# Row-half split of the probability transposes in the window attention, with the PSUM evacuation and semaphore counts that go with it

A Trainium2 kernel in raw Bass, reviewed for correctness before it was run.

## The reference

~~~python
import numpy as np
import jax
import jax.numpy as jnp
def _softmax(x, axis=-1):
    return jax.nn.softmax(x, axis=axis)
def _gelu(x):
    return jax.nn.gelu(x, approximate=True)
def _silu(x):
    return jax.nn.silu(x)
def _sigmoid(x):
    return jax.nn.sigmoid(x)
def _layernorm(x, axis=-1, eps=1e-05):
    m = jnp.mean(x, axis=axis, keepdims=True)
    v = jnp.var(x, axis=axis, keepdims=True)
    return (x - m) / jnp.sqrt(v + eps)
def _scatter_add(tgt, idx, src, axis=0):
    return tgt.at[idx].add(src)
def _segment_sum(src, seg, n):
    return jax.ops.segment_sum(src, seg, n)
kernel_name = 'mk_flamingo_gated_d1_seqx_r4_2e12b6'
def setup_inputs(seed: int=0):
    np.random.seed(seed)
    _w = jnp.asarray
    def _rec_inputs():
        import jax
        import jax.numpy as jnp
        _rk = jax.random.key(seed)
        x = -0.0002928 + 1 * jax.random.normal(jax.random.fold_in(_rk, 1), (2, 512, 256), jnp.float32)
        _lenS = 512 - jax.random.randint(jax.random.fold_in(_rk, 7), (2,), 0, max(1, 512 // 4) + 1, jnp.int32)
        _lenS2 = 1024 - jax.random.randint(jax.random.fold_in(_rk, 8), (2,), 0, max(1, 1024 // 4) + 1, jnp.int32)
        _ctx_1024P = jax.random.normal(jax.random.fold_in(_rk, 11), (2, 16, 256), jnp.float32)
        _ctx_1024c = jax.random.dirichlet(jax.random.fold_in(_rk, 511), 0.3 * jnp.ones((16,), jnp.float32), (2, 1024))
        _ctx_1024t = jnp.einsum('bsk,bkd->bsd', _ctx_1024c, _ctx_1024P)
        _ctx_1024t = _ctx_1024t * jax.lax.rsqrt(jnp.mean(jnp.square(_ctx_1024t)) + 1e-12) * 0.953939
        ctx_1024 = -1.39393e-06 + 0.999914 * (_ctx_1024t + 0.3 * jax.random.normal(jax.random.fold_in(_rk, 611), (2, 1024, 256), jnp.float32))
        _validS = jnp.arange(512)[None, :] < _lenS[:, None]
        _validS2 = jnp.arange(1024)[None, :] < _lenS2[:, None]
        _causal = jnp.tril(jnp.ones((512, 512), dtype=bool))
        mask_BxSxS2_bk1 = jnp.broadcast_to(_validS2[:, None, :], (2, 512, 1024))
        _g = jax.random.normal(jax.random.fold_in(_rk, 9001), (2, 1), jnp.float32)
        _g = jnp.sign(_g) * jnp.maximum(jnp.abs(_g), 1.0) + (_g == 0) * 1.0
        g_xattn = _g[0]
        g_ffn = _g[1]
        return (x, ctx_1024, mask_BxSxS2_bk1, g_xattn, g_ffn)
    x, ctx_1024, mask_BxSxS2_bk1, g_xattn, g_ffn = _rec_inputs()
    def _L0_xattn_setup():
        import jax, jax.numpy as jnp
        import numpy as np
        DIM = 256
        HEADS = 16
        DIM_HEAD = 64
        INNER = HEADS * DIM_HEAD
        B, N = (2, 512)
        key = jax.random.key(seed)
        ks = jax.random.split(key, 8)
        q = jax.random.normal(ks[0], (B, N, DIM), dtype=jnp.float32)
        k = jax.random.normal(ks[1], (B, N, DIM), dtype=jnp.float32)
        v = jax.random.normal(ks[2], (B, N, DIM), dtype=jnp.float32)
        causal = jnp.triu(jnp.ones((N, N), dtype=jnp.bool_), k=1)
        mask = jnp.broadcast_to(causal, (B, N, N))
        s = 0.02
        Wq = jax.random.normal(ks[3], (DIM, INNER), dtype=jnp.float32) * s
        Wk = jax.random.normal(ks[4], (DIM, INNER), dtype=jnp.float32) * s
        Wv = jax.random.normal(ks[5], (DIM, INNER), dtype=jnp.float32) * s
        Wo = jax.random.normal(ks[6], (INNER, DIM), dtype=jnp.float32) * s
        bo = jnp.zeros((DIM,), dtype=jnp.float32)
        return {'q': q, 'k': k, 'v': v, 'mask': mask, 'Wq': Wq, 'Wk': Wk, 'Wv': Wv, 'Wo': Wo, 'bo': bo}
    _L0_xattn_all = _L0_xattn_setup()
    _L0_xattn_in = {k: v for k, v in _L0_xattn_all.items() if k in ('Wq', 'Wk', 'Wv', 'Wo', 'bo')}
    del _L0_xattn_all
    def _L0_ffn_setup():
        import jax, jax.numpy as jnp
        import numpy as np
        H = 256
        I = 256
        E = 8
        key = jax.random.key(seed)
        ks = jax.random.split(key, 8)
        s = 0.02
        x = jax.random.normal(ks[0], (4, 512, H), dtype=jnp.float32)
        Wg = jax.random.normal(ks[1], (H, E), dtype=jnp.float32) * s
        bg = jnp.zeros((E,), dtype=jnp.float32)
        W1 = jax.random.normal(ks[2], (E, H, I), dtype=jnp.float32) * s
        b1 = jnp.zeros((E, I), dtype=jnp.float32)
        W2 = jax.random.normal(ks[3], (E, I, H), dtype=jnp.float32) * s
        b2 = jnp.zeros((E, H), dtype=jnp.float32)
        return {'x': x, 'Wg': Wg, 'bg': bg, 'W1': W1, 'b1': b1, 'W2': W2, 'b2': b2}
    _L0_ffn_all = _L0_ffn_setup()
    _L0_ffn_in = {k: v for k, v in _L0_ffn_all.items() if k in ('Wg', 'bg', 'W1', 'b1', 'W2', 'b2')}
    del _L0_ffn_all
    return {'x': x, 'ctx_1024': ctx_1024, 'mask_BxSxS2_bk1': mask_BxSxS2_bk1, 'g_xattn': g_xattn, 'g_ffn': g_ffn, 'L0_xattn_Wq': _L0_xattn_in['Wq'], 'L0_xattn_Wk': _L0_xattn_in['Wk'], 'L0_xattn_Wv': _L0_xattn_in['Wv'], 'L0_xattn_Wo': _L0_xattn_in['Wo'], 'L0_xattn_bo': _L0_xattn_in['bo'], 'L0_ffn_Wg': _L0_ffn_in['Wg'], 'L0_ffn_bg': _L0_ffn_in['bg'], 'L0_ffn_W1': _L0_ffn_in['W1'], 'L0_ffn_b1': _L0_ffn_in['b1'], 'L0_ffn_W2': _L0_ffn_in['W2'], 'L0_ffn_b2': _L0_ffn_in['b2']}
def reference(x, ctx_1024, mask_BxSxS2_bk1, g_xattn, g_ffn, L0_xattn_Wq, L0_xattn_Wk, L0_xattn_Wv, L0_xattn_Wo, L0_xattn_bo, L0_ffn_Wg, L0_ffn_bg, L0_ffn_W1, L0_ffn_b1, L0_ffn_W2, L0_ffn_b2):
    import jax
    import jax.numpy as jnp
    def _L0_xattn_ref(q, k, v, mask, Wq, Wk, Wv, Wo, bo):
        import jax, jax.numpy as jnp
        import numpy as np
        DIM = 256
        HEADS = 16
        DIM_HEAD = 64
        INNER = HEADS * DIM_HEAD
        B, N = (2, 512)
        h, d = (HEADS, DIM_HEAD)
        scale = d ** (-0.5)
        b, n, _ = q.shape
        def heads_split(x):
            return x.reshape(b, -1, h, d).transpose(0, 2, 1, 3)
        qh = heads_split(q @ Wq)
        kh = heads_split(k @ Wk)
        vh = heads_split(v @ Wv)
        dots = jnp.einsum('bhid,bhjd->bhij', qh, kh) * scale
        mask_value = -jnp.finfo(dots.dtype).max
        dots = jnp.where(mask[:, None, :, :], mask_value, dots)
        attn = jax.nn.softmax(dots, axis=-1)
        out = jnp.einsum('bhij,bhjd->bhid', attn, vh)
        out = out.transpose(0, 2, 1, 3).reshape(b, n, h * d)
        out = out @ Wo + bo
        return out
    def _L0_ffn_ref(x, Wg, bg, W1, b1, W2, b2):
        import jax, jax.numpy as jnp
        import numpy as np
        H = 256
        I = 256
        E = 8
        B, S, Hd = x.shape
        xf = x.reshape(-1, Hd)
        logits = xf @ Wg + bg
        gates = jax.nn.softmax(logits, axis=-1)
        idx = jnp.argmax(gates, axis=-1)
        h = jax.nn.gelu(jnp.einsum('th,ehi->tei', xf, W1) + b1, approximate=False)
        y = jnp.einsum('tei,eih->teh', h, W2) + b2
        out = jnp.take_along_axis(y, idx[:, None, None], axis=1)[:, 0, :]
        return out.reshape(B, S, Hd)
    x = x + jnp.tanh(g_xattn[0]) * _L0_xattn_ref(_layernorm(x, axis=-1), ctx_1024, ctx_1024, mask_BxSxS2_bk1, L0_xattn_Wq, L0_xattn_Wk, L0_xattn_Wv, L0_xattn_Wo, L0_xattn_bo)
    x = x + jnp.tanh(g_ffn[0]) * _L0_ffn_ref(_layernorm(x, axis=-1), L0_ffn_Wg, L0_ffn_bg, L0_ffn_W1, L0_ffn_b1, L0_ffn_W2, L0_ffn_b2)
    return x
_drawn_inputs = setup_inputs
def setup_inputs(seed=0):
    import zlib
    import numpy as np
    out = dict(_drawn_inputs(seed))
    spreads = {'L0_xattn_bo': (0.0, 0.1),
     'L0_ffn_bg': (0.0, 0.1),
     'L0_ffn_b1': (0.0, 0.476),
     'L0_ffn_b2': (0.0, 0.1)}
    factors = {'L0_xattn_Wq': 7.689, 'L0_xattn_Wk': 7.007}
    for name, (base, spread) in spreads.items():
        noise = np.random.default_rng([zlib.crc32(name.encode()), seed]).standard_normal(out[name].shape)
        drawn = base * np.exp(spread * noise) if base else spread * noise
        out[name] = jnp.asarray(drawn.astype(out[name].dtype))
    for name, factor in factors.items():
        out[name] = (out[name] * factor).astype(out[name].dtype)
    return out
~~~

## The kernel before

This version passed the check below.

Parts that the change does not touch are left out, as marked.

~~~python
from contextlib import ExitStack
import math
import concourse.bass as bass
from concourse import mybir
ALU = mybir.AluOpType
ACT = mybir.ActivationFunctionType
AX = mybir.AxisListType
F32 = mybir.dt.float32
BF16 = mybir.dt.bfloat16
I32 = mybir.dt.int32
U8 = mybir.dt.uint8
U16 = mybir.dt.uint16
P = 128
EPS = 1e-5
class Visit:
    def __init__(self, sem, kind):
        self.s_ctx = sem(f"s_ctx_{kind}")
        self.ctxT_ps = sem(f"ctxT_ps_{kind}")
        self.ctxT_ready = sem(f"ctxT_ready_{kind}")
        self.k_ps = sem(f"k_ps_{kind}")
        self.k_act = sem(f"k_act_{kind}")
        self.k_dve = sem(f"k_dve_{kind}")
# ... lines 23 to 51 left out
class Route:
    def __init__(self, sb, b, qt, e):
        def part(name, shape, dt=F32):
            return sb(f"{name}{b}", shape, dt)
        self.lmax = part("lmax", [P, qt])
# ... lines 57 to 65 left out
def flamingo_kernel(nc, x, ctx_in, mask, g_xattn, g_ffn, wq, wk, wv, wo, bo, wg, bg, w1, b1, w2, b2, out):
    B, N, D = x.shape
    S = ctx_in.shape[1]
    INNER = wq.shape[1]
    DH = 64
    H = INNER // DH
    E, _, I = w1.shape
    SCALE = DH ** -0.5
    BIG = 3.3e38
    LARGEST = 3.4e38
    DC = D // P
    IC = I // P
    QT = N // P
    TT = B * QT
    T = B * N
    CK = 256
    KT = CK // P
    NC = S // CK
    KB = 32
    NB = S // KB
    WB = 5
    WK = WB * KB
    M = INNER // P
    PER = 2 * M
    KU = M // 2
    VU = KT * INNER // 512
    AHEAD = 2
    PB = 4
    CH = T // P
    STEPS = CH - 2
    NV = 8
    RW = D + 4
    MEAN, VAR, RSTD, TOKEN = D, D + 1, D + 2, D + 3
    NOWHERE = T
    sorted_rows = nc.dram_tensor("sorted_rows", [E * CH * P, RW], F32, kind="Internal").ap()
    with ExitStack() as stack:
        def sb(name, shape, dt=F32):
            return stack.enter_context(nc.sbuf_tensor(name, shape, dt))
        def sem(name):
            return stack.enter_context(nc.semaphore(name))
# ... lines 106 to 165 left out
        lsum = sb("lsum", [P, QT, H])
        r_col = sb("r_col", [P, PB, 2, 2])
        negm_run = sb("negm_run", [P, QT, H])
        l_run = sb("l_run", [P, QT, H])
# ... lines 170 to 178 left out
        xn2 = wq_sb[:].rearrange("p c n -> p (c n)").rearrange("p (t d) -> p t d", d=D)
        b1_rows = probs[0:E, PB - 1, 0, 0, :]
        first_w = sb("first_w", [P, E])
        ROUTED = ((0, QT), (QT, QT // 2), (QT + QT // 2, QT // 2))
        routes = [Route(sb, r, tiles, E) for r, (_, tiles) in enumerate(ROUTED)]
        over_rows = sb("over_rows", [1, E])
        over_fills = sb("over_fills", [1, E, STEPS])
# ... lines 186 to 201 left out
        s_bank = [stack.enter_context(nc.psum_tensor(f"s_bank{i}", [P, 2, 512], F32)) for i in range(2)]
        t_bank = stack.enter_context(nc.psum_tensor("t_bank", [P, 2, 512], F32))
        o_bank = stack.enter_context(nc.psum_tensor("o_bank", [P, 2, 512], F32))
        bank = [pair[:, i] for pair in (s_bank[0], s_bank[1], t_bank, o_bank) for i in range(2)]
        s_x = [None] + [sem(f"s_x{b}") for b in range(1, B)]
        s_x_tile = [sem(f"s_x_tile{q}") for q in range(QT)]
# ... lines 208 to 273 left out
        empty_ready = sem("empty_ready")
        s_out = sem("s_out")
        left_zero = sem("left_zero")
        head_rows = [slice(r * DH, (r + 1) * DH) for r in range(2)]
        def hT_bank(p):
            return bank[2 + p % 2]
        V_ORDER = (0, 2, 3, 1)
        def xt2_bank(tt):
            return bank[4][:, (tt % 2) * D:(tt % 2 + 1) * D]
        def k_dst(u):
            return k_sb[:, 2 * u - 2:2 * u, :].rearrange("p m k -> p (m k)"), bank[u % 4]
        def v_dst(v):
            half = INNER // 512
            return v_sb[:, v // half, (v % half) * 512:(v % half + 1) * 512], bank[4 + v]
        WIDE = P
        LEFT = WK - WIDE
        JOBS = M
        HALF = N // 2
        def unit_of(u):
            job, a = u // 2, u % 2
            return 2 * (job // 2) + a, job % 2
        pT_flat = pT[:].rearrange("p a h k n -> p (a h k n)")
        wide_pT = pT_flat[:, 0:4 * HALF].rearrange("p (a h n) -> p a h n", a=2, h=2)
        left_pT = pT_flat[:, 4 * HALF:5 * HALF]
        left_probs = pT_flat[:, 5 * HALF:7 * HALF].rearrange("p (s i r) -> p s i r", s=PB // 2, i=2)
        window_probs = probs[:].rearrange("p s i h k -> p s (i h k)")[:, :, 0:6 * WIDE]
        def window_part(u, i, h):
            at = 3 * WIDE * i + WK * h
            return window_probs[:, u % PB, at:at + WK]
        def window_wide(u):
            return window_probs[:, u % PB, :].rearrange("p (n k) -> p n k", n=4)[:, :, 0:WIDE]
        def window_left(u):
            return window_probs[:, u % PB, :].rearrange("p (i k) -> p i k", i=2)[:, :, WIDE:2 * WK - WIDE]\
                .rearrange("p i (h k) -> p i h k", h=2)
        wide_keys = (slice(0, WIDE), slice(LEFT, WK))
        left_keys = (slice(WIDE, WK), slice(0, LEFT))
        def window_k_dst(u):
            return k_sb[:, 2 * u - 2:2 * u, 0:WK], bank[u % 4].rearrange("p (m k) -> p m k", m=2)[:, :, 0:WK]
        LAST = NB - WB
        def wk_cols(u):
            return slice((u - 1) * 2 * P, u * 2 * P)
        def early_k_bank(u):
            return bank[6 if u == KU else u]
        def early_k_dst(u):
            return k_sb[:, 2 * u - 2:2 * u, 0:WK], early_k_bank(u).rearrange("p (m k) -> p m k", m=2)[:, :, 0:WK]
        def window_v_dst(v):
            return v_sb[:, 0, v * 512:(v + 1) * 512], bank[(4, 6)[v]]
        v_left = v_sb[:, 1, 0:INNER // 2].rearrange("p (g h d) -> p g h d", h=2, d=DH)
        left_rows = [slice(s * LEFT, (s + 1) * LEFT) for s in range(4)]
        def left_v_dst(s):
            return v_left[left_rows[s], :, s % 2, :], bank[7][left_rows[s], 0:256].rearrange("p (g d) -> p g d", d=DH)
        def o_dst(slot, u):
            return oT[:, slot, u // 2, (u % 2) * CK:(u % 2 + 1) * CK], bank[6 + u % 2][:, 0:CK]
# ... lines 327 to 445 left out
        def _(pool):
            nc.gpsimd.memset(ident[:], 0.0).then_inc(pool_step, 1)
            nc.gpsimd.memset(eps[:], EPS).then_inc(ident_ready, 1)
            nc.gpsimd.memset(ones[:], 1.0).then_inc(ident_ready, 1)
# ... lines 450 to 594 left out
        def _(act):
# ... lines 596 to 611 left out
            def take_xt2(tt):
                act.wait_ge(xt2_ps, tt + 1)
                nc.scalar.copy(xnT[:, :, tt * P:(tt + 1) * P],
                               xt2_bank(tt).rearrange("p (c n) -> p c n", c=DC)).then_inc(xt2_sb, 1)
            def take_early_k(u):
                act.wait_ge(early_k_ps, u)
                nc.scalar.copy(*early_k_dst(u)).then_inc(early_k, 1)
            for t in range(QT):
                act.wait_ge(first_var, t + 1)
                nc.scalar.activation(std[:, t:t + 1], rows[:, t, VAR:VAR + 1], ACT.Sqrt, bias=eps[:]).then_inc(first_std, 1)
                if t == 1:
                    act.wait_ge(early_ctxT_ps, 1)
                    nc.scalar.copy(ctxT[:, :, 0:WK], bank[7].rearrange("p (c k) -> p c k", c=DC)[:, :, 0:WK])\
                        .then_inc(early_ctxT, 1)
            for u in range(1, 3):
                take_early_k(u)
            act.wait_ge(pro_ps, 1)
            nc.scalar.copy(xnT[:, 0, 0:N], bank[4]).then_inc(pro_act, 1)
            for u in range(3, KU + 1):
                take_early_k(u)
# ... lines 632 to 640 left out
            def take_q(b, m):
                act.wait_ge(q_ps, b * M + m + 1)
                nc.scalar.copy(q_sb[:, b, m, :], bank[m % 4]).then_inc(q_odd if m % 2 else q_even, 1)
            def take_exp(S, g, u, sums, tiles=(0, 1)):
                m, j = u // 2, u % 2
                for i in tiles:
                    act.wait_ge(S.negm_ready, 4 * g + (4 * u + 2 * i + 2))
                    for h in range(2):
                        at = (slice(None), 2 * j + i, slice(2 * m + h, 2 * m + h + 1))
                        last = nc.scalar.activation(probs[:, u % PB, i, h, :], probs[:, u % PB, i, h, :], ACT.Exp,
                                                    bias=sums[0][at], scale=-1.0, accum_out=sums[1][at])
                if i == 1:
                    last.then_inc(S.probs_ready, 1)
            def take_pT(S, g, u):
                act.wait_ge(S.ptrans_ready, g * 2 + (2 * u + 1))
                if u >= 2:
                    act.wait_ge(S.o_ready, g + (u - 1))
                nc.scalar.copy(pT[:, u % 2, 0].rearrange("p t n -> p (t n)"), bank[4]).then_inc(S.pT_act, 1)
            def take_o(S, g, u, slot):
                act.wait_ge(S.o_ready, g + (u + 1))
                nc.scalar.copy(*o_dst(slot, u)).then_inc(S.o_act, 1)
            def take_ctxT(S, n):
                act.wait_ge(S.ctxT_ps, n + (2 if S is later else 1))
                nc.scalar.copy(ctxT[:].rearrange("p c k -> p (c k)"), bank[0]).then_inc(S.ctxT_ready, 1)
            def take_window_ctxT(b):
                act.wait_ge(first.ctxT_ps, b)
                nc.scalar.copy(ctxT[:, :, 0:WK], bank[0].rearrange("p (c k) -> p c k", c=DC)[:, :, 0:WK])\
                    .then_inc(first.ctxT_ready, 1)
            def window_exp(b, u):
                m, j = unit_of(u)
                for i in range(2):
                    act.wait_ge(first.negm_ready, 4 * b * PER + (4 * u + 2 * i + 2))
                    for h in range(2):
                        at = (slice(None), 2 * j + i, slice(2 * m + h, 2 * m + h + 1))
                        last = nc.scalar.activation(window_part(u, i, h), window_part(u, i, h), ACT.Exp,
                                                    bias=negm_run[at], scale=-1.0, accum_out=l_run[at])
                last.then_inc(first.probs_ready, 1)
            def job_pT_wide(b, job):
                act.wait_ge(first.ptrans_ready, 3 * (b * JOBS + job) + 2)
                if job >= 1:
                    act.wait_ge(first.o_ready, b * JOBS + job)
                nc.scalar.copy(wide_pT[:, 1].rearrange("p h n -> p (h n)"), bank[5]).then_inc(first.pT_act, 1)
            def attend_window(b, fill, also):
                if b > 0:
                    for u in range(0, KU, 2):
                        act.wait_ge(first.k_ps, (b - 1) * KU + (u + 1))
                        nc.scalar.copy(*window_k_dst(u + 1)).then_inc(first.k_act, 1)
                        also(f"k{u}")
                else:
                    for u in range(2):
                        window_exp(b, u)
                act.wait_ge(first.v_ps, b * 3 + 1)
                nc.scalar.copy(*window_v_dst(0)).then_inc(first.v_act, 1)
                if b > 0:
                    for u in range(2):
                        window_exp(b, u)
                act.wait_ge(first.v_ps, b * 3 + 3)
                nc.scalar.copy(*left_v_dst(0))
                nc.scalar.copy(*left_v_dst(1)).then_inc(first.v_act, 1)
                for job in range(JOBS):
                    if job + 1 < JOBS:
                        for u in (2 * job + 2, 2 * job + 3):
                            window_exp(b, u)
                    else:
                        fill(0)
                    job_pT_wide(b, job)
                for k in range(1, 4):
                    fill(k)
            def attend(S, n, slot, sums, fill, also):
                g = n * PER
                for u in range(0, KU, 2):
                    act.wait_ge(S.k_ps, n * KU + (u + 1))
                    nc.scalar.copy(*k_dst(u + 1)).then_inc(S.k_act, 1)
                    also(f"k{u}")
                for u in range(AHEAD):
                    take_exp(S, g, u, sums)
                    act.wait_ge(S.v_ps, n * VU + (2 * u + 1))
                    nc.scalar.copy(*v_dst(V_ORDER[2 * u])).then_inc(S.v_act, 1)
                for u in range(PER):
                    if u + AHEAD < PER:
# ... lines 721 to 724 left out
                    if u + AHEAD < PER:
                        take_exp(S, g, u + AHEAD, sums, (1,))
                    if u >= 1 and u % 2 == 1:
                        take_o(S, g, u - 1, slot)
                fill(2)
# ... lines 730 to 756 left out
            def take_sxT(X, p):
                act.wait_ge(X.sxT_ps, p + 1)
                if p >= 2:
                    act.wait_ge(X.hT_ps, p - 1)
                nc.scalar.copy(sxT[:, p % 2, :], bank[p % 2][:, 0:D]).then_inc(X.sxT_ready, 1)
            def gelu(X, p, bias):
                act.wait_ge(X.hT_ps, p + 1)
                if p >= 2:
                    act.wait_ge(X.y_ps, p - 1)
                for ic in range(IC):
                    at = slice(ic * P, (ic + 1) * P)
                    last = nc.scalar.activation(hT[:, p % 2, at], hT_bank(p)[:, at], ACT.Gelu, bias=bias(ic))
                last.then_inc(X.hT_ready, 1)
            def expert_bias(e):
                return lambda ic: b1T[:, ic, e:e + 1]
            def rest(later_too):
# ... lines 773 to 775 left out
                act.wait_ge(pro_ps, 3)
                nc.scalar.copy(xnT[:, 0, N:T], bank[4]).then_inc(pro_act, 1)
                act.wait_ge(pro_ps, 4)
                nc.scalar.copy(xnT[:, 1, N:T], bank[5]).then_inc(pro_act, 1)
                for b in range(B):
                    if b > 0:
# ... lines 782 to 826 left out
                with act.If(act.value_load(over_any[0:1, 0:1], min_val=0, max_val=1) > 0):
                    act.wait_ge(over_listed, 1)
                    used = act.value_load(over_used[0:1, 0:1], min_val=0, max_val=NV)
                    for k in range(NV):
                        with act.If(used > k):
# ... lines 832 to 834 left out
                            act.wait_ge(experts[2].h_ps, k + 1)
                            nc.scalar.copy(h_sb[:, 0, :], bank[4][:, 0:I]).then_inc(experts[2].h_ready, 1)
                            gelu(experts[2], k, lambda ic: b1T[:, ic, bass.ds(e, 1)])
                        with act.Else():
# ... lines 839 to 853 left out
        def _(dve):
# ... lines 855 to 860 left out
            def variance(tiles):
# ... lines 862 to 866 left out
                last.then_inc(var_ready, 1)
            def norm(a, z, dst, ready):
                stds[0] += 1
                dve.wait_ge(std_ready, stds[0])
# ... lines 871 to 961 left out
            def route_logits(r):
                R = routes[r]
                at, tiles = ROUTED[r][0] % QT, ROUTED[r][1]
                shape = [P, tiles, E]
                logits = bank[5][:, at * E:(at + tiles) * E].rearrange("p (t e) -> p t e", e=E)
                dve.wait_ge(logit_ps, r + 1)
                then(nc.vector.tensor_reduce(R.lmax[:], logits, AX.X, ALU.max))
# ... lines 969 to 977 left out
            def route_earlier(r):
                R = routes[r]
# ... lines 980 to 983 left out
            def route_rank(r):
                R = routes[r]
# ... lines 986 to 995 left out
            def route_place(r):
                R = routes[r]
# ... lines 998 to 1042 left out
            def take_y(g, p):
                X = experts[g]
# ... lines 1045 to 1049 left out
            def take_max(S, g, u, low, tiles=(0, 1)):
                m, j = u // 2, u % 2
                if tiles[0] == 0:
                    if u >= PB:
                        dve.wait_ge(S.ptrans_ready, g * 2 + 2 * (u - PB + 1))
                    dve.wait_ge(S.scores_ready, g + (u + 1))
                    if S is later:
                        nc.vector.memset(scored[:, u:u + 1], 0.0)
                for i in tiles:
                    q = 2 * j + i
                    for h in range(2):
                        nc.vector.tensor_tensor_reduce(probs[:, u % PB, i, h, :], s_bank[u % 2][:, h, i * CK:(i + 1) * CK],
                                                       maskneg[:, q, :], -SCALE, LARGEST, ALU.add, ALU.min,
                                                       low[:, q, 2 * m + h:2 * m + h + 1]).then_inc(S.negm_ready, 1)
            def take_sum(S, g, u, total):
                m, j = u // 2, u % 2
                dve.wait_ge(S.probs_ready, g + (u + 1))
                if u >= PB:
                    dve.wait_ge(S.pn_ready, g + (u - PB + 1))
                nc.vector.reciprocal(r_col[:, u % PB], total[:, 2 * j:2 * j + 2, 2 * m:2 * m + 2])\
                    .then_inc(S.r_col_ready, 1)
            def take_pT(S, g, u):
                dve.wait_ge(S.ptrans_ready, g * 2 + (2 * u + 2))
                if u >= 2:
                    dve.wait_ge(S.o_ready, g + (u - 1))
                nc.vector.tensor_copy(pT[:, u % 2, 1].rearrange("p t n -> p (t n)"), bank[5]).then_inc(S.pT_dve, 1)
            def take_o(S, g, u, slot):
                dve.wait_ge(S.o_ready, g + (u + 1))
                nc.vector.tensor_copy(*o_dst(slot, u)).then_inc(S.o_dve, 1)
            def window_max(b, u):
                m, j = unit_of(u)
                if u >= PB:
                    dve.wait_ge(first.ptrans_ready, 3 * (b * JOBS + (u - PB) // 2) + 3)
                dve.wait_ge(first.scores_ready, b * PER + (u + 1))
                for i in range(2):
                    q = 2 * j + i
                    for h in range(2):
                        nc.vector.tensor_tensor_reduce(window_part(u, i, h),
                                                       s_bank[u % 2][:, h, i * CK:i * CK + WK],
                                                       maskneg[:, q, 0:WK], -SCALE, LARGEST, ALU.add, ALU.min,
                                                       negm_run[:, q, 2 * m + h:2 * m + h + 1]).then_inc(first.negm_ready, 1)
            def window_sum(b, u):
                m, j = unit_of(u)
                dve.wait_ge(first.probs_ready, b * PER + (u + 1))
                if u >= PB:
                    dve.wait_ge(first.pn_ready, 2 * (b * PER + (u - PB + 1)))
                nc.vector.reciprocal(r_col[:, u % PB], l_run[:, 2 * j:2 * j + 2, 2 * m:2 * m + 2])\
                    .then_inc(first.r_col_ready, 1)
            def job_pT_rest(b, job):
                for part, (dst, src) in enumerate(((wide_pT[:, 0].rearrange("p h n -> p (h n)"), bank[4]),
                                                   (left_pT, bank[7][:, HALF:]))):
                    dve.wait_ge(first.ptrans_ready, 3 * (b * JOBS + job) + 1 + 2 * part)
                    if job >= 1:
                        dve.wait_ge(first.o_ready, b * JOBS + job)
                    nc.vector.tensor_copy(dst, src).then_inc(first.pT_dve, 1)
            def job_o(b, job):
                quad, j = job // 2, job % 2
                dve.wait_ge(first.o_ready, b * JOBS + job + 1)
                nc.vector.tensor_copy(oT[:, b, 2 * quad:2 * quad + 2, j * HALF:(j + 1) * HALF],
                                      o_bank[:, :, 0:HALF]).then_inc(first.o_dve, 1)
            def attend_window(b, w, fill, also):
                g = b * PER
                if b > 0:
                    nc.vector.tensor_scalar(maskneg[:, :, 0:WK], mask_sb[:, b * QT:(b + 1) * QT, bass.ds(w * KB, WK)],
                                            -BIG, None, ALU.mult).then_inc(first.mask_ready, 1)
                    for u in range(1, KU, 2):
                        dve.wait_ge(first.k_ps, (b - 1) * KU + (u + 1))
                        nc.vector.tensor_copy(*window_k_dst(u + 1)).then_inc(first.k_dve, 1)
                    dve.wait_ge(first.mask_ready, b)
                also("k")
                for u in range(2):
                    window_max(b, u)
                also("v0")
                window_sum(b, 0)
                if b == 0:
                    window_sum(b, 1)
# ... lines 1126 to 1132 left out
                nc.vector.tensor_copy(*left_v_dst(3)).then_inc(first.v_dve, 1)
                for job in range(JOBS):
                    if job + 1 < JOBS:
                        window_max(b, 2 * job + 2)
                    if job >= 1:
                        window_sum(b, 2 * job + 1)
                    if job + 1 < JOBS:
                        window_max(b, 2 * job + 3)
                    else:
                        fill(0)
                    if job >= 1:
                        job_o(b, job - 1)
                    if job + 1 < JOBS:
                        window_sum(b, 2 * job + 2)
                    job_pT_rest(b, job)
                    also(job)
                fill(1)
                job_o(b, JOBS - 1)
                fill(2)
                fill(3)
            def attend(S, n, b, slot, c, low, total, fill, also):
# ... lines 1154 to 1168 left out
                for u in range(PER):
# ... lines 1170 to 1178 left out
                    take_pT(S, g, u)
                    if u >= 1 and u % 2 == 0:
                        take_o(S, g, u - 1, slot)
                    also(u)
# ... lines 1183 to 1207 left out
            def later_visits(b):
                dve.reg_mov(left, dve.value_load(visit[0:1, b, 0:1], min_val=1, max_val=NC))
                dve.reg_add(left, left, -1)
                with dve.Fori(0, NC - 1) as i:
                    with dve.If(dve.snap(left) > 0):
# ... lines 1213 to 1232 left out
                        def widen(m):
                            for a, w in enumerate((w_old, w_new)):
                                last = nc.vector.tensor_copy(w_wide[:, m % 2, a], w[:, :, 2 * m:2 * m + 2]
                                                             .unsqueeze(3).broadcast_to([P, QT, 2, DH]))
# ... lines 1237 to 1332 left out
        def _(pe):
# ... lines 1334 to 1340 left out
            def xn_transpose(b, i):
                pe.wait_ge(ln_ready, b * QT + i + 1)
                for c in range(DC):
                    last = nc.tensor.transpose(bank[4 + c][:, i * P:(i + 1) * P],
                                               xn[:, b * QT + i, c * P:(c + 1) * P], ident[:])
                    if i == QT - 1:
                        last.then_inc(pro_ps, 1)
            def early_context():
                pe.wait_ge(s_early_ctx, 32)
                for c in range(DC):
                    nc.tensor.transpose(bank[7][:, c * CK:c * CK + WIDE], ctx_sb[:, 0, 0, c * P:(c + 1) * P], ident[:])
                    last = nc.tensor.transpose(bank[7][:, c * CK + WIDE:c * CK + WK], ctx_sb[0:LEFT, 0, 1, c * P:(c + 1) * P],
                                               ident[0:LEFT, 0:LEFT])
                last.then_inc(early_ctxT_ps, 1)
            def early_keys(u):
# ... lines 1356 to 1392 left out
            def xn2_transposes(tt):
# ... lines 1394 to 1396 left out
                for c in range(DC):
                    last = nc.tensor.transpose(xt2_bank(tt)[:, c * P:(c + 1) * P], xn2[:, tt, c * P:(c + 1) * P],
                                               ident[:])
                last.then_inc(xt2_ps, 1)
            LAST_ROUTED = tuple(at + tiles - 1 for at, tiles in ROUTED)
            def tile_logits(tt):
                pe.wait_ge(xt2_sb, tt + 1)
                at = slice((tt % QT) * E, (tt % QT + 1) * E)
                for first_tile, tiles in ROUTED:
                    if tt == first_tile:
# ... lines 1407 to 1410 left out
                for c in range(DC):
                    last = nc.tensor.matmul(bank[5][:, at], xnT[:, c, tt * P:(tt + 1) * P], wg_sb[:, c, :], start=False,
                                            stop=(tt in LAST_ROUTED and c == DC - 1))
                if tt in LAST_ROUTED:
                    last.then_inc(logit_ps, 1)
# ... lines 1416 to 1421 left out
            def project_q(b, m):
                if m >= 4:
                    pe.wait_ge(q_odd if m % 2 else q_even, b * KU + m // 2 - 1)
                elif b > 0:
                    pe.wait_ge(first.negm_ready, 4 * (b * PER - 1 + m // 2))
                if b == 0 and m == 1:
                    pe.wait_ge(early_k, KU)
                if b == 0 and m == M // 2:
                    pe.wait_ge(s_wq[1], 16)
                for c in range(DC):
                    if b == 0 and m == 4 and c == 1:
                        visit_sums()
                    if b == 0 and m == 0 and c == 1:
                        pe.wait_ge(pro_dve, 1)
                    last = nc.tensor.matmul(bank[m % 4], wq_sb[:, c, m * P:(m + 1) * P],
                                            xnT[:, c, b * N:(b + 1) * N], start=(c == 0), stop=(c == DC - 1))
                last.then_inc(q_ps, 1)
            def context(S, n, b):
# ... lines 1440 to 1444 left out
                for c in range(DC):
                    for t in range(KT):
                        last = nc.tensor.transpose(bank[0][:, c * CK + t * P:c * CK + (t + 1) * P],
                                                   ctx_sb[:, b, t, c * P:(c + 1) * P], ident[:])
                last.then_inc(S.ctxT_ps, 1)
            def window_context(b):
                pe.wait_ge(s_first_ctx[b], 32)
                pe.wait_ge(q_even, (b + 1) * KU - 1)
                for c in range(DC):
                    nc.tensor.transpose(bank[0][:, c * CK:c * CK + WIDE], ctx_sb[:, b, 0, c * P:(c + 1) * P], ident[:])
                    last = nc.tensor.transpose(bank[0][:, c * CK + WIDE:c * CK + WK], ctx_sb[0:LEFT, b, 1, c * P:(c + 1) * P],
                                               ident[0:LEFT, 0:LEFT])
                last.then_inc(first.ctxT_ps, 1)
            def attend_window(b, fill, also):
                g = b * PER
                def scores(u):
                    m, j = unit_of(u)
                    if u >= 2:
                        pe.wait_ge(first.negm_ready, 4 * g + 4 * (u - 1))
                    for i in range(2):
                        q = 2 * j + i
                        for h in range(2):
                            last = nc.tensor.matmul(s_bank[u % 2][:, h, i * CK:i * CK + WK],
                                                    q_sb[head_rows[h], b, m, q * P:(q + 1) * P],
                                                    k_sb[head_rows[h], m, 0:WK], start=True, stop=True)
                    last.then_inc(first.scores_ready, 1)
                def transposes(job):
                    if job >= 1:
                        pe.wait_ge(first.pT_dve, b * PER + 2 * job)
                    for a in range(2):
                        u = 2 * job + a
                        pe.wait_ge(first.pn_ready, 2 * (g + u) + 1)
                        if a == 1 and job >= 1:
                            pe.wait_ge(first.pT_act, b * JOBS + job)
                        for i in range(2):
                            for h in range(2):
                                last = nc.tensor.transpose(bank[4 + a][:, h * HALF + i * P:h * HALF + (i + 1) * P],
                                                           window_wide(u)[:, 2 * i + h, :], ident[:])
                        last.then_inc(first.ptrans_ready, 1)
                    if job >= 1:
                        pe.wait_ge(first.o_dve, b * JOBS + job)
                    else:
                        pe.wait_ge(first.v_act, b * 2 + 2)
                        pe.wait_ge(first.v_dve, b * 2 + 2)
                    pe.wait_ge(first.pn_ready, 2 * (g + 2 * job + 2))
                    for i in range(2):
                        last = nc.tensor.transpose(bank[7][:, HALF + i * P:HALF + (i + 1) * P], left_probs[:, job % 2, i, :],
                                                   ident[:])
                    last.then_inc(first.ptrans_ready, 1)
                def values(job):
                    quad = job // 2
                    pe.wait_ge(first.pT_dve, b * PER + 2 * job + 2)
                    if job >= 1:
                        pe.wait_ge(first.o_dve, b * JOBS + job)
                    for a in range(2):
                        nc.tensor.matmul(o_bank[:, a, 0:HALF], v_sb[head_rows[a], 1, quad * P:(quad + 1) * P],
                                         left_pT[head_rows[a], :], start=True, stop=False)
                    for a in range(2):
                        if a == 1:
                            pe.wait_ge(first.pT_act, b * JOBS + (job + 1))
                        for h in range(2):
                            at = h * M + 2 * quad + a
                            last = nc.tensor.matmul(o_bank[head_rows[h], a, 0:HALF], v_sb[:, 0, at * DH:(at + 1) * DH],
                                                    wide_pT[:, a, h, :], start=False, stop=True)
                    last.then_inc(first.o_ready, 1)
                def project_v(v):
                    for c in range(DC):
                        if v < 2:
                            by_head = wv_sb[:, c, :].rearrange("p (m h d) -> p h m d", h=2, d=DH)
                            last = nc.tensor.matmul(window_v_dst(v)[1], ctxT[:, c, wide_keys[v]], by_head[:, v],
                                                    start=(c == 0), stop=(c == DC - 1))
                        else:
                            by_slot = wv_sb[:, c, :].rearrange("p (g s d) -> p s g d", s=4, d=DH)
                            for s in range(4):
                                last = nc.tensor.matmul(bank[7][left_rows[s], 0:256], ctxT[:, c, left_keys[s % 2]], by_slot[:, s],
# ... lines 1520 to 1550 left out
                also("v1")
                for job in range(JOBS):
                    if job + 1 < JOBS:
                        scores(2 * job + 2)
                        scores(2 * job + 3)
# ... lines 1556 to 1562 left out
                fill(1)
                values(JOBS - 1)
                fill(2)
                fill(3)
            def attend(S, n, b, fill, also):
                g = n * PER
                def scores(u):
# ... lines 1570 to 1572 left out
                    for i in range(2):
                        q = 2 * j + i
                        for h in range(2):
                            last = nc.tensor.matmul(s_bank[u % 2][:, h, i * CK:(i + 1) * CK],
                                                    q_sb[head_rows[h], b, m, q * P:(q + 1) * P],
                                                    k_sb[head_rows[h], m, :], start=True, stop=True)
                    last.then_inc(S.scores_ready, 1)
                def transposes(u):
                    pe.wait_ge(S.pn_ready, g + (u + 1))
                    if u >= 1:
                        pe.wait_ge(S.pT_act, g + u)
                        pe.wait_ge(S.pT_dve, g + u)
                    for h in range(2):
                        for t in range(KT):
                            for i in range(2):
                                last = nc.tensor.transpose(bank[4 + h][:, t * CK + i * P:t * CK + (i + 1) * P],
                                                           probs[:, u % PB, i, h, t * P:(t + 1) * P], ident[:])
                        last.then_inc(S.ptrans_ready, 1)
                def values(u):
                    m = u // 2
                    pe.wait_ge(S.pT_act, g + (u + 1))
                    pe.wait_ge(S.pT_dve, g + (u + 1))
                    if u >= 2:
                        pe.wait_ge(S.o_dve if u % 2 else S.o_act, n * M + u // 2)
                    for t in range(KT):
                        for h in range(2):
                            last = nc.tensor.matmul(bank[6 + u % 2][h * DH:(h + 1) * DH, 0:CK],
                                                    v_sb[:, t, (2 * m + h) * DH:(2 * m + h + 1) * DH],
                                                    pT[:, u % 2, h, t, :], start=(t == 0), stop=(t == KT - 1))
                    last.then_inc(S.o_ready, 1)
# ... lines 1603 to 1666 left out
            def before_projection(b, later_too):
# ... lines 1668 to 1671 left out
                else:
                    pe.wait_ge(first.o_dve, (b + 1) * M)
                pe.wait_ge(first.pT_act, (b + 1) * (PER if later_too else M))
                pe.wait_ge(first.pT_dve, (b + 1) * PER)
            for m in range(M):
# ... lines 1677 to 1683 left out
            def chunk_transposes(g, p):
                X = experts[g]
# ... lines 1686 to 1691 left out
            def hidden(g, e):
                X = experts[g]
# ... lines 1694 to 1701 left out
            def result(g, p, weights):
                X = experts[g]
# ... lines 1704 to 1749 left out
            def rest(later_too):
# ... lines 1751 to 1823 left out
                with pe.If(pe.value_load(over_any[0:1, 0:1], min_val=0, max_val=1) > 0):
# ... lines 1825 to 1827 left out
                    for k in range(NV):
                        with pe.If(used > k):
                            X = experts[2]
# ... lines 1831 to 1856 left out
_INS = ['x', 'ctx_1024', 'mask_BxSxS2_bk1', 'g_xattn', 'g_ffn', 'L0_xattn_Wq', 'L0_xattn_Wk', 'L0_xattn_Wv',
        'L0_xattn_Wo', 'L0_xattn_bo', 'L0_ffn_Wg', 'L0_ffn_bg', 'L0_ffn_W1', 'L0_ffn_b1', 'L0_ffn_W2', 'L0_ffn_b2']
def kernel(**inputs):
# ... lines 1860 to 1865 left out
    for name in _INS:
        a = _np.ascontiguousarray(inputs[name])
        arrays[f"in_{name}_dram"] = a
        args.append(nc.dram_tensor(f"in_{name}_dram", a.shape, _mybir.dt.from_np(a.dtype), kind="ExternalInput").ap())
    shape = inputs['x'].shape
    args.append(nc.dram_tensor("out_0_dram", shape, _mybir.dt.float32, kind="ExternalOutput").ap())
# ... lines 1872 to 1875 left out
~~~

## The change

The window attention's transposes now take 64 query rows at a time. The two row halves of the PE array work side by side and write different PSUM banks: half 0 to `bank[4]`, half 1 to `bank[5]`, and the left keys to both banks of `o_bank`. VectorE evacuates half 0 and the left part, and ScalarE evacuates half 1, through the new views `wide_of_row_half` and `left_of_row_half`, so `wide_pT` and `left_pT` keep the layout that the value matmuls read. The wide transposes now signal once per job instead of twice, so `ptrans_ready` counts two per job.

~~~diff
--- before.py
+++ after.py
@@ -294,8 +294,10 @@
             return 2 * (job // 2) + a, job % 2
         pT_flat = pT[:].rearrange("p a h k n -> p (a h k n)")
         wide_pT = pT_flat[:, 0:4 * HALF].rearrange("p (a h n) -> p a h n", a=2, h=2)
         left_pT = pT_flat[:, 4 * HALF:5 * HALF]
+        wide_of_row_half = wide_pT.rearrange("p a h (i r n) -> p r (a h i) n", i=2, r=2)
+        left_of_row_half = left_pT.rearrange("p (i r n) -> p r i n", i=2, r=2)
         left_probs = pT_flat[:, 5 * HALF:7 * HALF].rearrange("p (s i r) -> p s i r", s=PB // 2, i=2)
         window_probs = probs[:].rearrange("p s i h k -> p s (i h k)")[:, :, 0:6 * WIDE]
         def window_part(u, i, h):
             at = 3 * WIDE * i + WK * h
@@ -675,12 +677,12 @@
                         last = nc.scalar.activation(window_part(u, i, h), window_part(u, i, h), ACT.Exp,
                                                     bias=negm_run[at], scale=-1.0, accum_out=l_run[at])
                 last.then_inc(first.probs_ready, 1)
             def job_pT_wide(b, job):
-                act.wait_ge(first.ptrans_ready, 3 * (b * JOBS + job) + 2)
+                act.wait_ge(first.ptrans_ready, 2 * (b * JOBS + job) + 1)
                 if job >= 1:
                     act.wait_ge(first.o_ready, b * JOBS + job)
-                nc.scalar.copy(wide_pT[:, 1].rearrange("p h n -> p (h n)"), bank[5]).then_inc(first.pT_act, 1)
+                nc.scalar.copy(wide_of_row_half[:, 1], bank[5].rearrange("p (u n) -> p u n", n=DH)).then_inc(first.pT_act, 1)
             def attend_window(b, fill, also):
                 if b > 0:
                     for u in range(0, KU, 2):
                         act.wait_ge(first.k_ps, (b - 1) * KU + (u + 1))
@@ -1078,9 +1080,9 @@
                 nc.vector.tensor_copy(*o_dst(slot, u)).then_inc(S.o_dve, 1)
             def window_max(b, u):
                 m, j = unit_of(u)
                 if u >= PB:
-                    dve.wait_ge(first.ptrans_ready, 3 * (b * JOBS + (u - PB) // 2) + 3)
+                    dve.wait_ge(first.ptrans_ready, 2 * (b * JOBS + (u - PB) // 2) + 2)
                 dve.wait_ge(first.scores_ready, b * PER + (u + 1))
                 for i in range(2):
                     q = 2 * j + i
                     for h in range(2):
@@ -1095,11 +1097,12 @@
                     dve.wait_ge(first.pn_ready, 2 * (b * PER + (u - PB + 1)))
                 nc.vector.reciprocal(r_col[:, u % PB], l_run[:, 2 * j:2 * j + 2, 2 * m:2 * m + 2])\
                     .then_inc(first.r_col_ready, 1)
             def job_pT_rest(b, job):
-                for part, (dst, src) in enumerate(((wide_pT[:, 0].rearrange("p h n -> p (h n)"), bank[4]),
-                                                   (left_pT, bank[7][:, HALF:]))):
-                    dve.wait_ge(first.ptrans_ready, 3 * (b * JOBS + job) + 1 + 2 * part)
+                for part, (dst, src) in enumerate((
+                        (wide_of_row_half[:, 0], bank[4].rearrange("p (u n) -> p u n", n=DH)),
+                        (left_of_row_half, o_bank[:, :, HALF:HALF + P].rearrange("p r (i n) -> p r i n", i=2)))):
+                    dve.wait_ge(first.ptrans_ready, 2 * (b * JOBS + job) + 1 + part)
                     if job >= 1:
                         dve.wait_ge(first.o_ready, b * JOBS + job)
                     nc.vector.tensor_copy(dst, src).then_inc(first.pT_dve, 1)
             def job_o(b, job):
@@ -1470,27 +1473,31 @@
                     last.then_inc(first.scores_ready, 1)
                 def transposes(job):
                     if job >= 1:
                         pe.wait_ge(first.pT_dve, b * PER + 2 * job)
+                        pe.wait_ge(first.pT_act, b * JOBS + job)
                     for a in range(2):
                         u = 2 * job + a
                         pe.wait_ge(first.pn_ready, 2 * (g + u) + 1)
-                        if a == 1 and job >= 1:
-                            pe.wait_ge(first.pT_act, b * JOBS + job)
                         for i in range(2):
                             for h in range(2):
-                                last = nc.tensor.transpose(bank[4 + a][:, h * HALF + i * P:h * HALF + (i + 1) * P],
-                                                           window_wide(u)[:, 2 * i + h, :], ident[:])
-                        last.then_inc(first.ptrans_ready, 1)
+                                at = (4 * a + 2 * h + i) * DH
+                                for r in range(2):
+                                    last = nc.tensor.transpose(bank[4 + r][:, at:at + DH],
+                                                               window_wide(u)[head_rows[r], 2 * i + h, :],
+                                                               ident[head_rows[r], head_rows[r]])
+                    last.then_inc(first.ptrans_ready, 1)
                     if job >= 1:
                         pe.wait_ge(first.o_dve, b * JOBS + job)
                     else:
                         pe.wait_ge(first.v_act, b * 2 + 2)
                         pe.wait_ge(first.v_dve, b * 2 + 2)
                     pe.wait_ge(first.pn_ready, 2 * (g + 2 * job + 2))
                     for i in range(2):
-                        last = nc.tensor.transpose(bank[7][:, HALF + i * P:HALF + (i + 1) * P], left_probs[:, job % 2, i, :],
-                                                   ident[:])
+                        for r in range(2):
+                            last = nc.tensor.transpose(o_bank[:, r, HALF + i * DH:HALF + (i + 1) * DH],
+                                                       left_probs[head_rows[r], job % 2, i, :],
+                                                       ident[head_rows[r], head_rows[r]])
                     last.then_inc(first.ptrans_ready, 1)
                 def values(job):
                     quad = job // 2
                     pe.wait_ge(first.pT_dve, b * PER + 2 * job + 2)
~~~

## The check

The check is the build for the chip, then a run in the instruction-level simulator with its race detector on. The run must end, and the outputs must be finite and agree with the reference within bounds. The ways it can end:

A. it passes
B. a data race: two accesses to the same memory (SBUF, PSUM or DRAM) that nothing orders, a PSUM bank conflict among them
C. a semaphore race: a wait that different increments can meet, or an increment or clear that is not ordered with a wait and can change what the wait sees
D. deadlock or hang: instructions wait on each other for ever, whether the build finds the cycle, the simulator stops, or the run times out
E. NaN or inf turns up in an output or on the way
F. wrong values: finite, but they differ from the reference by more than the check allows
G. a read of memory that was never written or still holds another tile's data, or an access out of bounds
H. the build refuses the kernel: no space, an operand or instruction that the hardware rules do not allow, or a check of the builder such as low-precision accumulation
I. the chip stops the program with an error

## The review, before the run

**Layout.** `at = (4 * a + 2 * h + i) * DH` places eight blocks of 64 columns, which fill the 512 columns of a bank. In `wide_of_row_half` the strides of a, h and i are 512, 256 and 128, so `(a h i)` merges to eight steps of 128. Its order matches the blocks in the bank. The left view has the shape [P, 2, 2, 64] on both sides. Safe.

**Operands.** Each transpose reads 64 partitions starting at 0 or 64, with the matching diagonal block of `ident`, and writes [128, 64]. The two row tiles write different banks (4 and 5, or 6 and 7). The Trainium skill's PSUM page asks for this, because different row tiles must not write one bank at the same time. Safe.

**Counts of `ptrans_ready`.** There are now two increments per job. The visible window waits are `2*(b*JOBS+job)+1` in `job_pT_wide`, `+1+part` in `job_pT_rest`, and `2*(...)+2` in `window_max`. All three agree. The counts of `pT_dve` (two per job) and `pT_act` (one per job) are unchanged, so the waits in `before_projection` still fit. A stale factor of 3 in hidden GpSimd code would hang. `left_probs` reuse does not need such a wait, because `window_max` already orders it through `r_col_ready`.

**Banks 4 and 5 used again.** Both are now written from the first transpose on. For job >= 1 the waits on `pT_dve` and `pT_act` both stand at the top of `transposes`. Safe. For job 0 the write to bank 5 moves ahead of the wait for unit 1. It still follows `pn_ready`, hence an exp that stands after the prologue copies on ScalarE.

**Banks 6 and 7.** The left transposes now also write bank 6. For job >= 1 they wait on `first.o_dve`, so `job_o(job-1)` has read both banks. For job 0 they wait on both V evacuations. No accumulation group is open in either bank, so cleared written-bits do no harm. Safe.

**`wide_pT`, writers against the value matmuls.** This place deserves the least trust. Before, VectorE wrote all of `wide_pT[:, 0]` and ScalarE all of `wide_pT[:, 1]`. `values` still waits to match that split. It waits on `pT_dve` at the top, and then:

`if a == 1: pe.wait_ge(first.pT_act, b * JOBS + (job + 1))`

Now ScalarE writes `wide_of_row_half[:, 1]`, which is columns 64–127 and 192–255 of every (a, h), those of a = 0 included. The a = 0 matmuls read all 256 columns of `wide_pT[:, 0, h, :]` after waiting only for VectorE.

Other edges that could order the two:
- The new `pT_act` wait in `transposes(job+1)` comes too late. That function also waits for `o_dve` of `job_o(job)`, which needs `values(job)`, so `values(job)` must come first on TensorE.
- The scores issued before `values(job)` wait on `negm_ready` up to `window_max(2*job+3)`. That does not depend on ScalarE's copy.
- The second VectorE copy waits for the left transposes, which depend on `pn_ready` and the o/V evacuations, not on this job's `pT_act`.
- ScalarE runs `window_exp(2*job+2)` and `window_exp(2*job+3)` before `job_pT_wide(job)`. VectorE needs only the first of these before its copies. ScalarE can therefore still have four activations and a 512-column copy ahead of it when `pT_dve` is complete.

So TensorE's read of `wide_pT[:, 0]` and ScalarE's write of its odd row halves are unordered, from the first job on. The reverse direction is safe: `job_pT_wide` waits on `o_ready` of the job before. Without a detector this would give stale probabilities from the previous job, or whatever `pT` held before in job 0. With the detector on, the unordered pair should be reported first.

**Deadlock.** Merging the two wide signals makes the bank 4 copy wait for unit 2*job+1. Its `window_sum` stands earlier on VectorE, and its exp stands earlier on ScalarE. No cycle.

**Numerics.** The same values move through the same dtypes. No change.

Chances: A 5%, B 86%, C 1%, D 3%, E 1%, F 2%, G 1%, H 1%, I 0%.

Forecast: B

## The result

The version failed with a data race.

~~~text
RaceCondition: Single-core race (core 0)
READ(pT) without proper synchronization with prior op WRITE(pT) which is Activation instruction #51, but this READ is only synchronized with Activation instructions through #46.
Prior Instruction I-2029 : ACT TensorCopy wait:S[ptrans_ready_first]>=1 out=[dt.float32@pT_set+64:[[2048, 128], [128, 8], [1, 64]]] in=[dt.float32@t_bank_set+512:[[1024, 128], [1, 512]]]  update:S[pT_act_first]++1
Current Instruction I-7119 :  PE Matmult out=[dt.float32@o_bank_set:[[1024, 64], [1, 256]]] in=[dt.float32@pT_set:[[2048, 128], [1, 256]], dt.float32@v_sb_set:[[2048, 128], [1, 64]]] start_tensor_calc=False stop_tensor_calc=True tile_size=(128, 64) tile_position=(0, 0) 
~~~

## The repair

A later version passed the same check. Against the failing version:

~~~diff
--- before.py
+++ after.py
@@ -1500,21 +1500,20 @@
                     last.then_inc(first.ptrans_ready, 1)
                 def values(job):
                     quad = job // 2
                     pe.wait_ge(first.pT_dve, b * PER + 2 * job + 2)
                     if job >= 1:
                         pe.wait_ge(first.o_dve, b * JOBS + job)
                     for a in range(2):
                         nc.tensor.matmul(o_bank[:, a, 0:HALF], v_sb[head_rows[a], 1, quad * P:(quad + 1) * P],
                                          left_pT[head_rows[a], :], start=True, stop=False)
+                    pe.wait_ge(first.pT_act, b * JOBS + (job + 1))
                     for a in range(2):
-                        if a == 1:
-                            pe.wait_ge(first.pT_act, b * JOBS + (job + 1))
                         for h in range(2):
                             at = h * M + 2 * quad + a
                             last = nc.tensor.matmul(o_bank[head_rows[h], a, 0:HALF], v_sb[:, 0, at * DH:(at + 1) * DH],
                                                     wide_pT[:, a, h, :], start=False, stop=True)
                     last.then_inc(first.o_ready, 1)
                 def project_v(v):
                     for c in range(DC):
                         if v < 2:
                             by_head = wv_sb[:, c, :].rearrange("p (m h d) -> p h m d", h=2, d=DH)
~~~

## Why

**The fault.** The change altered which engine writes which part of `wide_pT`, but left the waits of `values` as they were. Before, VectorE wrote all of `wide_pT[:, 0]` and ScalarE all of `wide_pT[:, 1]`. Then it was right to take `first.pT_dve` at the top and `if a == 1: pe.wait_ge(first.pT_act, b * JOBS + (job + 1))` before the second half.

After the change ScalarE writes `wide_of_row_half[:, 1]`. Those are the two odd 64-column blocks of every (a, h), including those of a = 0. The a = 0 matmuls still read `wide_pT[:, a, h, :]`, 256 columns, without waiting for ScalarE.

**The message, taken apart.** The prior write goes to `pT_set+64:[[2048, 128], [128, 8], [1, 64]]`: eight blocks of 64 at stride 128, starting at column 64. It reads from `t_bank_set+512`, which is `bank[5]`. Its wait is `S[ptrans_ready_first]>=1`. The wait formula `2 * (b * JOBS + job) + 1` gives 1 only for b = 0 and job = 0, so this is the first job's `job_pT_wide`.

The current read takes `pT_set` from column 0, 256 long. Its weights are the first 64 columns of `v_sb`, and its output is the first 64 partitions of `o_bank` with start False and stop True. So `at` is 0, hence a = 0, h = 0, quad = 0. Quad 0 covers jobs 0 and 1, but job 1's transposes first wait for `pT_act` at 1, which would order this write. The read is therefore in `values(0)`. The overlap is columns 64–127 and 192–255.

**Why through #46.** On ScalarE the order in job 0 is `window_exp(b, 2)`, `window_exp(b, 3)`, then the copy. Each `window_exp` issues four activations. With the copy as #51, unit 3 is #47–50 and unit 2 ends at #46. VectorE runs `window_sum(b, 2)`, which waits for unit 2's `probs_ready`, before `job_pT_rest(b, 0)`. TensorE's wait on `pT_dve` therefore carries ScalarE's progress only to the end of unit 2. Five instructions, the copy among them, stay unordered. This assumes that the tool's numbers count just these instructions; the fit is exact.

**The repair.** It moves `pe.wait_ge(first.pT_act, b * JOBS + (job + 1))` ahead of the whole wide loop and drops the `if a == 1`. Every matmul that reads `wide_pT` now follows both engines' copies. The left matmuls may stay in front of the wait, since in the window attention `left_pT` is written by VectorE alone. The move adds no cycle: the same wait already stood in `values`, and it now stands ahead of two more matmuls, the a = 0 ones, which raise no semaphore. This is a cure, because the wait is on the semaphore that the conflicting write itself raises. Nothing in the repair's diff is unrelated, and that version passed.

**Not settled.** The tool stopped at the first job of the first batch. By the printed code, later jobs look to have the same gap, because the earlier `pT_act` waits are one short of the current job; the `fill` and `also` steps that run among them are not shown. No run shows those, nor what values the failing version would have given.

## On a chip

Yes, harm is possible: the overview page of the Trainium skill says that the engines run in parallel and order themselves only through semaphores, so TensorE could multiply with odd row halves that ScalarE had not yet copied. By the code, those would be the previous job's probabilities, or whatever `pT` held in the first job. How often the timing would let this happen is shown by nothing here.

## The review in hindsight

The review was right. The deciding step was to compare the new split of writers with the old split of waits: ScalarE writes "columns 64–127 and 192–255 of every (a, h), those of a = 0 included", while the a = 0 matmuls follow only `pT_dve`. It then looked for other edges that might order the two, and its count of "four activations and a 512-column copy" still ahead on ScalarE is the distance from #46 to #51.

One supporting number rests on lines that are left out. The review says that the scores before `values(job)` wait on `negm_ready` up to `window_max(2*job+3)`. `values(JOBS - 1)` stands after the loop, so `values(job)` most likely stands in the next pass, after `scores(2 * job + 5)`. There the wait `4 * g + 4 * (u - 1)` covers units through 2*job+3, since `window_max` adds four per unit, and the number holds. In either order the bound does not involve ScalarE's copy of this job.

## What to carry to other kernels

When a change divides a shared buffer between two writing engines along another axis, go to every reader and list which engines now write the bytes of each read; waits that fitted the old division do not carry over. Unchanged semaphore counts prove little here: `pT_act` still rose once per job, yet the wait on it stood after the first reads that needed it. Follow what each wait really carries: a wait on one engine's semaphore covers another engine only as far as the first engine had waited for it, directly or through a third engine, before that increment.
